# A change to a kernel

A Trainium2 kernel in raw Bass. Each change is traced through the code before it is run; then its result is given, and at the end why.

## The inputs

From the reference program:

~~~python
kernel_name = 'mk_conv_seq_d2_conv_nchw512_56f4fe'
~~~

The reference program's inputs, by name, type and shape:

~~~text
x: float32 [4, 512, 64, 64]
L0_conv_wq: float32 [512, 512]
L0_conv_wk: float32 [512, 512]
L0_conv_wv: float32 [512, 512]
L0_conv_dw_kernel: float32 [1536, 1, 5, 5]
L0_conv_pw_kernel: float32 [1536, 8, 1, 1]
L0_conv_proj_kernel: float32 [512, 1024, 1, 1]
L0_conv_bn_gamma: float32 [512]
L0_conv_bn_beta: float32 [512]
L0_conv_bn_mean: float32 [512]
L0_conv_bn_var: float32 [512]
L1_conv_w_branch: float32 [4, 128, 512]
L1_conv_b_branch: float32 [4, 128]
L1_conv_bn_gamma: float32 [4, 128]
L1_conv_bn_beta: float32 [4, 128]
L1_conv_w_att1: float32 [64, 512]
L1_conv_b_att1: float32 [64]
L1_conv_w_att2: float32 [512, 64]
L1_conv_b_att2: float32 [512]
L1_conv_w_fuse: float32 [512, 512]
L1_conv_b_fuse: float32 [512]
L1_conv_ln_gamma: float32 [512]
L1_conv_ln_beta: float32 [512]
~~~

## The kernel

This version passes the check below. Parts that the changes do not touch are left out, as marked.

~~~python
from contextlib import ExitStack
import concourse.bass as bass
from concourse import mybir
F32 = mybir.dt.float32
ALU = mybir.AluOpType
ACT = mybir.ActivationFunctionType
AX_X = mybir.AxisListType.X
P = 128
B, C, H, W = 4, 512, 64, 64
N = H * W
KT = C // P
HD = 8
HEADS = C // HD
HS = 4
SH = HEADS // HS
CH = 512
NCH = N // CH
CR = CH // W
KS = 5
HALO = KS // 2
TS = 4
# ... lines 22 to 24 left out
TO = H // TS
TT = TO * TO
# ... lines 27 to 29 left out
M = HD * PL
# ... lines 31 to 33 left out
SKIP = TN * PL % P
TURNS = BLOCKS // 4
NG = 3 * HEADS
PARTS = [(0, TG // 2), (TG // 2, 3 * TG // 4), (3 * TG // 4, TG)]
IT = B * HS
TILES = 2 * HS
EPS_ATT, EPS_BN, EPS_LN, EPS_GRAD = 1e-15, 1e-5, 1e-6, 1e-8
# ... lines 41 to 47 stand in the diff
    with ExitStack() as ctx:
        def sb(name, shape):
            return ctx.enter_context(nc.sbuf_tensor(name, shape, F32))
        def sem(name):
            return ctx.enter_context(nc.semaphore(name))
# ... lines 53 to 57 left out
        zeros = sb("zeros", [P, KT * W2])
# ... lines 59 to 62 left out
        stored = sem("prep_stored")
# ... lines 64 to 66 left out
        with nc.Block() as block:
            @block.sync
            def _(sp):
                sp.dma_start(dw_sb[:, :], io["dwT"]).then_inc(loaded, 16)
                sp.dma_start(pw_sb[:, :], io["pwT"]).then_inc(loaded, 16)
                sp.dma_start(sel_sb[:, :, :, :].rearrange("k r o p -> k (r o p)"), io["tap_sel"]).then_inc(loaded, 16)
                sp.dma_start(rep_sb[:, :], io["row_rep"]).then_inc(loaded, 16)
                sp.wait_ge(zeroed, 1)
                for b in range(B):
                    for row in (0, H2 - 1):
                        sp.dma_start(dram["x2"][b].rearrange("m p n -> p m n")[:, :, row * W2:(row + 1) * W2],
                                     zeros[:, 0:KT * W2].rearrange("p (m w) -> p m w", w=W2)).then_inc(stored, 16)
                sp.wait_ge(copied, NP + 3)
                for hs in range(HS):
                    sp.dma_start(dram["taps"][hs],
                                 taps_sb[:, hs * 3 * SH:(hs + 1) * 3 * SH, :].rearrange("p g t -> p (g t)")).then_inc(stored, 16)
                sp.wait_ge(stored, 16 * (2 * B + HS))
            @block.tensor
            def _(pe):
                pe.wait_ge(loaded, 64)
                for n in range(NP):
                    if n >= 8:
                        pe.wait_ge(copied, n - 7)
                    for i in range(2):
                        a, b, oy, ox = points[2 * n + i]
                        cols = [(dx, dx - TS * b + ox) for dx in range(KS) if 0 <= dx - TS * b + ox < TS]
                        for dx, rx in cols:
                            last = nc.tensor.matmul(banks[n % 8][:, i * NG:(i + 1) * NG], sel_sb[:, rx, TS * a + oy, :],
                                                    dw_sb[:, :].rearrange("k (g d) -> k g d", d=KS)[:, :, dx],
                                                    start=(dx == cols[0][0]), stop=(dx == cols[-1][0]))
                    last.then_inc(product, 1)
                for n in range(3):
                    pe.wait_ge(copied, NP + n - 7)
                    nc.tensor.matmul(banks[(NP + n) % 8][:, 0:PC], rep_sb[:, :],
                                     pw_sb[:, n * PC:(n + 1) * PC], start=True, stop=True).then_inc(product, 1)
            @block.vector
            def _(dve):
                nc.vector.memset(zeros[:, :], 0.0).then_inc(zeroed, 1)
                for n in range(NP):
                    dve.wait_ge(product, n + 1)
                    nc.vector.tensor_copy(taps_sb[:, :, 2 * n:2 * n + 2],
                                          banks[n % 8][:, 0:2 * NG].rearrange("p (n g) -> p g n", g=NG)).then_inc(copied, 1)
                for n in range(3):
                    dve.wait_ge(product, NP + n + 1)
                    nc.vector.tensor_copy(
                        taps_sb[:, n * NG // 3:(n + 1) * NG // 3, NTAP:GT],
                        banks[(NP + n) % 8][:, 0:PC].rearrange("p (g o) -> p g o", o=HD)).then_inc(copied, 1)
def attention(nc, banks, io, dram):
    with ExitStack() as ctx:
        def sb(name, shape):
            return ctx.enter_context(nc.sbuf_tensor(name, shape, F32))
        def sem(name):
            return ctx.enter_context(nc.semaphore(name))
        XR = 2
        x_sb = sb("x_sb", [P, XR, KT, CH])
        w_sb = sb("w_sb", [P, KT, 3, P])
# ... lines 123 to 140 left out
        const_loaded = sem("att_const_loaded")
# ... lines 142 to 169 left out
        T_Q, T_K, T_V = range(3)
        FIRST_TURN = NCH
        WRITES = len(PARTS)
        KEY_BANK, VALUE_BANK, SCORE_BANK = banks[3], banks[4], banks[5]
# ... lines 174 to 197 left out
        with nc.Block() as block:
# ... lines 199 to 440 left out
            def _(dve):
# ... lines 442 to 505 left out
                pairs(dve, first, steady, final)
            @block.gpsimd
            def _(pool):
                with pool.Fori(0, IT) as it:
                    with pool.Fori(0, SH // 2) as jj:
                        for par in range(2):
                            pool.wait_ge(taps_loaded, 16 * (it + 1))
                            pool.wait_ge(head_done[par], START + SH // 2 * it + jj)
                            for t in range(3):
                                g = taps[:, :, :].rearrange("p (j t) n -> p j t n", t=3)[:, 2 * jj + par, t, :]
                                tap = g[:, 0:NTAP].rearrange("p (d r) -> p d r", r=PL)[:, :, None, :].to_broadcast(
                                    [P, len(SHIFTS), HD, PL])
                                point = g[:, NTAP:GT][:, None, :, None].to_broadcast([P, len(SHIFTS), HD, PL])
# ... lines 519 to 634 stand in the diff
            return ctx.enter_context(nc.sbuf_tensor(name, shape, F32))
        def sem(name):
            return ctx.enter_context(nc.semaphore(name))
        XR = CR + 2
        feat = sb("feat", [P, NE, N])
        xb = sb("xb", [P, KT, XR * W2])
        dx = sb("dx", [P, 2, XR, W])
        side = sb("side", [P, 2, XR, W])
# ... lines 643 to 650 stand in the diff
        w_fuse = sb("w_fuse", [P, KT, C])
        w_image = sb("w_image", [P, KT, C])
        w_att1 = sb("w_att1", [P, KT, HID])
        w_att2 = sb("w_att2", [HID, C])
        b_att1 = sb("b_att1", [HID, 1])
        vec = sb("edge_vec", [P, len(VEC), KT])
        bn_scale = sb("bn_scale", [P, NE])
        bn_shift = sb("bn_shift", [P, NE])
        z_shift = sb("z_shift", [P, KT])
        row_sum = sb("row_sum", [P, KT])
# ... lines 661 to 664 left out
        mean_w = sb("mean_w", [P, P])
        centred = sb("centred", [P, 2, KT, CH])
        square = sb("square", [P, KT, CH])
# ... lines 668 to 675 stand in the diff
        xb_used = [sem(f"xb_used{k}") for k in range(KT)]
        names = ["side", "vert", "dx", "smooth", "diag", "rows", "sobel_v", "sobel_h", "cross",
                 "squares", "sum", "sum_lap", "edges"]
        done = {n: sem(f"{n}_done") for n in names}
        branched = sem("branched")
        feat_ready = sem("feat_ready")
# ... lines 682 to 688 left out
        fused = sem("fused")
        z_evac = [sem(f"z_evac{m}") for m in range(KT)]
        squared = sem("squared")
        var_ready = sem("var_ready")
        std_ready = sem("std_ready")
        rstd_ready = sem("rstd_ready")
        normed = [sem("normed_v"), sem("normed_p")]
        activated = sem("activated")
        out_ready = sem("out_ready")
        x_out_loaded = [sem(f"x_out_loaded{i}") for i in range(2)]
        stored = [sem(f"out_stored{i}") for i in range(2)]
        Z_BANKS, VAR_BANK = banks[4:8], banks[0]
# ... lines 701 to 749 stand in the diff
                            last = nc.tensor.matmul(Z_BANKS[m][:, :], w_image[:, k, m * P:(m + 1) * P],
                                                    feat[:, k, j * CH:(j + 1) * CH], start=(k == 0), stop=(k == KT - 1))
                        last.then_inc(fused, 1)
                def variance(b, j):
                    pe.wait_ge(std_ready, START + NCH * b + j)
                    for m in range(KT):
                        pe.wait_ge(squared, KT * NCH * b + KT * j + m + 1)
# ... lines 757 to 772 stand in the diff
                                                start=(k == 0), stop=(k == KT - 1))
                    last.then_inc(hidden_mm, 1)
                    pe.wait_ge(hidden_ready, b + 1)
                    for m in range(KT):
                        last = nc.tensor.matmul(banks[2][:, m:m + 1], w_att2[:, m * P:(m + 1) * P], hidden[:, 0:1],
                                                start=True, stop=True)
                    last.then_inc(gate_mm, 1)
# ... lines 780 to 807 stand in the diff
                    act.wait_ge(done["sum"], n)
                    nc.scalar.activation(edge[:, s, 0, :].rearrange("p (r w) -> p r w", w=W), sobel_v[:, s, :, :], ACT.Sqrt,
                                         bias=eps[:, 0:1])
                    act.wait_ge(done["sum_lap"], START + n)
                    nc.scalar.activation(edge[:, s, 3, :].rearrange("p (r w) -> p r w", w=W), lap_sq[:, s, :, :], ACT.Sqrt,
                                         bias=eps[:, 1:2]).then_inc(done["edges"], 1)
                def centre(b, j):
                    act.wait_ge(stored[j % 2], 16 * START + 16 * (NCH // 2) * b + 16 * (j // 2))
                    for m in range(KT):
                        act.wait_ge(fused, START + KT * NCH * b + KT * j + m + 1)
                        if m == 0:
                            act.wait_ge(var_ready, START + NCH * b + j)
                        nc.scalar.activation(square[:, m, :], Z_BANKS[m][:, :], ACT.Square,
                                             bias=z_shift[:, m:m + 1]).then_inc(squared, 1)
                        nc.scalar.activation(centred[:, j % 2, m, :], Z_BANKS[m][:, :], ACT.Identity,
                                             bias=z_shift[:, m:m + 1]).then_inc(z_evac[m], 1)
                def finish(b, j):
                    act.wait_ge(var_ready, START + NCH * b + j + 1)
                    act.wait_ge(rstd_ready, START + NCH * b + j)
                    nc.scalar.activation(std[:, :], VAR_BANK[:, :], ACT.Sqrt, bias=eps[:, 2:3]).then_inc(std_ready, 1)
                    for m in range(KT):
# ... lines 829 to 837 stand in the diff
                            if k >= 1:
                                roots(b, j, k - 1)
                        act.wait_ge(branched, START + KT * NCH * b + KT * j + KT)
                        for e in range(NE):
# ... lines 842 to 847 stand in the diff
                    for m in range(KT):
                        nc.scalar.activation(gate[:, m:m + 1], banks[2][:, m:m + 1], ACT.Sigmoid,
                                             bias=v("b_att2")[:, m:m + 1]).then_inc(gate_ready, 1)
                    for j in range(NCH + 1):
                        if j < NCH:
# ... lines 853 to 882 stand in the diff
                    x = xb[:, k, :].rearrange("p (r w) -> p r w", w=W2)
                    dve.wait_ge(xb_loaded[k], 16 * NCH * b + 16 * j + 16)
                    nc.vector.tensor_tensor(dx[:, s, :, :], x[:, :, 2:W2], x[:, :, 0:W], ALU.subtract).then_inc(done["dx"], 1)
                    dve.wait_ge(done["side"], u + 1)
# ... lines 887 to 894 stand in the diff
                    nc.vector.tensor_tensor(sobel_v[:, s, :, :], smooth[:, s, 2:XR, :], smooth[:, s, 0:CR, :],
                                            ALU.subtract).then_inc(done["sobel_v"], 1)
                    dve.wait_ge(done["rows"], u + 1)
# ... lines 898 to 907 stand in the diff
                    nc.vector.reciprocal(rstd[:, :], std[:, :]).then_inc(rstd_ready, 1)
                    dve.wait_ge(rstd_ready, START + NCH * b + j + 1)
                    for m in (0, 2):
                        dve.wait_ge(z_evac[m], START + NCH * b + j + 1)
                        nc.vector.tensor_tensor(centred[:, j % 2, m, :], centred[:, j % 2, m, :], rstd[:, :],
                                                ALU.mult).then_inc(normed[0], 1)
                def residual(b, j):
                    dve.wait_ge(x_out_loaded[j % 2], 16 * (NCH // 2) * b + 16 * (j // 2) + 16)
                    for m in range(KT):
                        dve.wait_ge(activated, KT * NCH * b + KT * j + m + 1)
# ... lines 918 to 927 stand in the diff
                    nc.vector.tensor_scalar(pooled[:, :], row_sum[:, :], 1.0 / N, None, ALU.mult).then_inc(pooled_ready, 1)
                    dve.wait_ge(gate_ready, KT * (b + 1))
                    for k in range(KT):
                        nc.vector.tensor_scalar(w_image[:, k, :], w_fuse[:, k, :], gate[:, k:k + 1], None,
                                                ALU.mult).then_inc(image_ready, 1)
# ... lines 933 to 938 stand in the diff
                    s = k % 2
                    x = xb[:, k, :].rearrange("p (r w) -> p r w", w=W2)
# ... lines 941 to 948 stand in the diff
                    pool.wait_ge(done["squares"], START + n)
# ... lines 950 to 970 stand in the diff
        "tiles": nc.dram_tensor("tiles_dram", [3, P, PL, TN], F32, kind="Internal").ap(),
        "conv_q": nc.dram_tensor("conv_q_dram", [SH, M, TT], F32, kind="Internal").ap(),
        "att": nc.dram_tensor("att_dram", [B, TILES, P, N], F32, kind="Internal").ap(),
        "x2": nc.dram_tensor("x2_dram", [B, KT, P, H2 * W2], F32, kind="Internal").ap(),
    }
    with ExitStack() as ctx:
# ... lines 977 to 983 stand in the diff
           L1_conv_bn_gamma, L1_conv_bn_beta, L1_conv_w_att1, L1_conv_b_att1, L1_conv_w_att2, L1_conv_b_att2,
           L1_conv_w_fuse, L1_conv_b_fuse, L1_conv_ln_gamma, L1_conv_ln_beta):
# ... lines 986 to 1001 left out
    vectors = [a(L0_conv_bn_gamma), a(L0_conv_bn_beta), a(L0_conv_bn_mean), a(L0_conv_bn_var),
               a(L1_conv_b_branch).reshape(C), a(L1_conv_bn_gamma).reshape(C), a(L1_conv_bn_beta).reshape(C),
# ... lines 1004 to 1022 left out
    feeds, io = {}, {}
    for name, value in arrays.items():
        feeds[f"in_{name}"] = np.ascontiguousarray(value)
        io[name] = nc.dram_tensor(f"in_{name}", value.shape, F32, kind="ExternalInput").ap()
# ... lines 1027 to 1030 left out
~~~

## The check

Each version is built for the chip and then run in the instruction-level simulator with its race detector on. The run must end, and the outputs must be finite and agree with the reference within bounds. A version can fail by a data race, a semaphore race, a deadlock, NaN or inf, wrong values, a read of memory that it has not written, or a refusal by the build. The simulator fills memory that was never written with NaN and refuses most reads of bytes that still belong to an earlier tile. The race detector takes semaphore waits and drains, with what follows from them, as order. Queue order serves between TensorE's matmuls and transposes, except in the row-tile case below; on another engine it does not order a compute instruction's write after an earlier compute instruction's read, whatever the distance. It also counts as data races, when nothing orders them, two engines on one PSUM bank and 32-partition quadrant, reads included; two matmuls from different row tiles of one tiling mode into one bank and quadrant; and two Pool instructions in which different Q7 cores both read or both write the same 16 partitions, the cores being counted from each operand's start partition. A wait on an engine's compute instruction covers its earlier compute instructions. Most reads of SBUF or PSUM bytes last written under another tensor's name are refused, padding included.

## Change 1, to the kernel above

~~~diff
--- before.py
+++ after.py
@@ -41,7 +41,7 @@
 NE = 4
 H2, W2 = H + 2, W + 2
 HID = C // 8
-START = 1
+START = 2
 VEC = ["bn0_gamma", "bn0_beta", "bn0_mean", "bn0_var", "b_branch", "bn1_gamma", "bn1_beta",
        "b_att2", "b_fuse", "ln_gamma", "ln_beta"]
 def prepare(nc, banks, io, dram):
@@ -519,116 +519,6 @@
                                 last = nc.gpsimd.tensor_tensor(
                                     toeplitz[:, par, t, :].rearrange("p (d o r) -> p d o r", o=HD, r=PL), tap, point, ALU.mult)
                             last.then_inc(toeplitz_ready, 1)
-def project(nc, banks, io, dram):
-    with ExitStack() as ctx:
-        def sb(name, shape):
-            return ctx.enter_context(nc.sbuf_tensor(name, shape, F32))
-        def sem(name):
-            return ctx.enter_context(nc.semaphore(name))
-        w_sb = sb("proj_w", [P, TILES, C])
-        att = sb("proj_att", [P, 2, TILES, CH])
-        x_sb = sb("proj_x", [P, 2, KT, CH])
-        x2_sb = sb("proj_x2", [P, 2, KT, CR * W2])
-        vec = sb("proj_vec", [P, len(VEC), KT])
-        scale = sb("proj_scale", [P, KT])
-        root = sb("proj_root", [P, KT])
-        shift = sb("proj_shift", [P, KT])
-        eps = sb("proj_eps", [P, 1])
-        const_loaded = sem("proj_const_loaded")
-        set_up = sem("proj_set_up")
-        rooted = sem("proj_rooted")
-        scaled = sem("proj_scaled")
-        att_loaded = [sem(f"att_loaded{i}") for i in range(2)]
-        res_loaded = [sem(f"res_loaded{i}") for i in range(2)]
-        projected = sem("projected")
-        shifted = sem("shifted")
-        summed = [[sem(f"summed{par}{m}") for m in range(KT)] for par in range(2)]
-        x2_written = [sem(f"x2_written{i}") for i in range(2)]
-        CHUNKS = B * NCH
-        def v(name):
-            return vec[:, VEC.index(name), :]
-        with nc.Block() as block:
-            @block.sync
-            def _(sp):
-                for s in x2_written:
-                    sp.sem_inc(s, 16 * START)
-                sp.dma_start(w_sb[:, :, :].rearrange("p t o -> p (t o)"), io["projT"]).then_inc(const_loaded, 16)
-                sp.dma_start(vec[:, :, :].rearrange("p v m -> p (v m)"), io["vec"]).then_inc(const_loaded, 16)
-                def load(i, par):
-                    c = 2 * i + par
-                    n = (c % NCH) * CH
-                    sp.dma_start(att[:, par, :, :], dram["att"][c // NCH].rearrange("t p n -> p t n")[:, :, bass.ds(n, CH)]
-                                 ).then_inc(att_loaded[par], 16)
-                    sp.dma_start(x_sb[:, par, :, :], io["x"][c // NCH].rearrange("(k p) n -> p k n", p=P)[:, :, bass.ds(n, CH)]
-                                 ).then_inc(res_loaded[par], 16)
-                def store(i, par):
-                    c = 2 * i + par
-                    n = (c % NCH) * (CR * W2) + W2
-                    for m in range(KT):
-                        sp.wait_ge(summed[par][m], START + i + 1)
-                    sp.dma_start(dram["x2"][c // NCH].rearrange("m p n -> p m n")[:, :, bass.ds(n, CR * W2)],
-                                 x2_sb[:, par, :, :]).then_inc(x2_written[par], 16)
-                for par in range(2):
-                    load(0, par)
-                with sp.Fori(0, CHUNKS // 2 - 1) as i:
-                    for par in range(2):
-                        store(i, par)
-                        load(i + 1, par)
-                for par in range(2):
-                    store(CHUNKS // 2 - 1, par)
-                for par in range(2):
-                    sp.wait_ge(x2_written[par], 16 * START + 16 * CHUNKS // 2)
-            @block.tensor
-            def _(pe):
-                pe.wait_ge(const_loaded, 32)
-                with pe.Fori(0, CHUNKS // 2) as i:
-                    for par in range(2):
-                        pe.wait_ge(att_loaded[par], 16 * i + 16)
-                        for m in range(KT):
-                            pe.wait_ge(summed[par][m], START + i)
-                            for k in range(TILES):
-                                last = nc.tensor.matmul(banks[KT * par + m][:, :], w_sb[:, k, m * P:(m + 1) * P],
-                                                        att[:, par, k, :], start=(k == 0), stop=(k == TILES - 1))
-                            last.then_inc(projected, 1)
-            @block.scalar
-            def _(act):
-                act.wait_ge(set_up, 1)
-                nc.scalar.activation(root[:, :], v("bn0_var"), ACT.Sqrt, bias=eps[:, 0:1]).then_inc(rooted, 1)
-                act.wait_ge(scaled, 3)
-                with act.Fori(0, CHUNKS // 2) as i:
-                    for par in range(2):
-                        act.wait_ge(res_loaded[par], 16 * i + 16)
-                        for m in range(KT):
-                            nc.scalar.activation(x_sb[:, par, m, :], x_sb[:, par, m, :], ACT.Identity,
-                                                 bias=shift[:, m:m + 1]).then_inc(shifted, 1)
-            @block.vector
-            def _(dve):
-                for s in summed[0] + summed[1]:
-                    dve.sem_inc(s, START)
-                nc.vector.memset(x2_sb[:, :, :, :].rearrange("p a m n -> p (a m n)"), 0.0)
-                nc.vector.memset(eps[:, :], EPS_BN)
-                dve.wait_ge(const_loaded, 32)
-                nc.vector.tensor_copy(shift[:, :], v("bn0_mean")).then_inc(set_up, 1)
-                dve.wait_ge(rooted, 1)
-                nc.vector.reciprocal(scale[:, :], root[:, :]).then_inc(scaled, 1)
-                dve.wait_ge(scaled, 1)
-                nc.vector.tensor_tensor(scale[:, :], scale[:, :], v("bn0_gamma"), ALU.mult).then_inc(scaled, 1)
-                dve.wait_ge(scaled, 2)
-                nc.vector.tensor_tensor(root[:, :], scale[:, :], shift[:, :], ALU.mult).then_inc(rooted, 1)
-                dve.wait_ge(rooted, 2)
-                nc.vector.tensor_tensor(shift[:, :], v("bn0_beta"), root[:, :], ALU.subtract).then_inc(scaled, 1)
-                with dve.Fori(0, CHUNKS // 2) as i:
-                    for par in range(2):
-                        dve.wait_ge(x2_written[par], 16 * START + 16 * i)
-                        for m in range(KT):
-                            c = KT * 2 * i + KT * par + m
-                            dve.wait_ge(shifted, c + 1)
-                            dve.wait_ge(projected, c + 1)
-                            nc.vector.scalar_tensor_tensor(
-                                out=x2_sb[:, par, m, :].rearrange("p (r w) -> p r w", w=W2)[:, :, 1:W + 1],
-                                in0=banks[KT * par + m][:, :].rearrange("p (r w) -> p r w", w=W), scalar=scale[:, m:m + 1],
-                                in1=x_sb[:, par, m, :].rearrange("p (r w) -> p r w", w=W),
-                                op0=ALU.mult, op1=ALU.add).then_inc(summed[par][m], 1)
 def edges(nc, banks, io, dram, out):
     with ExitStack() as ctx:
         def sb(name, shape):
@@ -643,8 +533,6 @@
         smooth = sb("smooth", [P, 2, XR, W])
         sobel_h = sb("sobel_h", [P, 2, CR, W])
         sobel_v = sb("sobel_v", [P, 2, CR, W])
-        lap = sb("lap", [P, 2, CR, W])
-        diag = sb("diag", [P, 2, CR, W])
         lap_sq = sb("lap_sq", [P, 2, CR, W])
         edge = sb("edge", [P, 2, NE, CH])
         w_branch = sb("w_branch", [P, KT, NE, P])
@@ -668,8 +556,23 @@
         std = sb("std", [P, CH])
         rstd = sb("rstd", [P, CH])
         x_out = sb("x_out", [P, 2, KT, CR * W2])
-        eps = sb("edge_eps", [P, 3])
+        w_proj = sb("w_proj", [P, TILES, C])
+        att, x_res, x2_sb = centred, square, x_out[:, 1, :, :]
+        scale = sb("proj_scale", [P, KT])
+        root = sb("proj_root", [P, KT])
+        shift = sb("proj_shift", [P, KT])
+        eps = sb("edge_eps", [P, 4])
         const_loaded = sem("edge_const_loaded")
+        set_up = sem("proj_set_up")
+        rooted = sem("proj_rooted")
+        scaled = sem("proj_scaled")
+        att_loaded = [sem(f"att_loaded{i}") for i in range(2)]
+        att_used = [sem(f"att_used{i}") for i in range(2)]
+        res_loaded = sem("res_loaded")
+        projected = sem("projected")
+        shifted = sem("shifted")
+        summed = sem("summed")
+        x2_written = sem("x2_written")
         ready = sem("edge_const_ready")
         mean_ready = sem("mean_ready")
         xb_loaded = [sem(f"xb_loaded{k}") for k in range(KT)]
@@ -701,49 +604,102 @@
         def v(name):
             return vec[:, VEC.index(name), :]
         def before(b, j, k):
-            return KT * NCH * b + KT * j + max(k - 1, 0)
+            return KT * NCH * b + KT * j + k - 1
+        def images(start, edge_maps, fusion):
+            def chunks(b, p, eng):
+                edge_maps(b, p, 0, True)
+                with eng.Fori(1, NCH) as j:
+                    edge_maps(b, p, j, False)
+                if p is not None:
+                    edge_maps(None, p, None, False)
+            def run(eng):
+                start()
+                chunks(None, 0, eng)
+                with eng.Fori(0, B - 1) as b:
+                    chunks(b, b + 1, eng)
+                    fusion(b, b + 1)
+                chunks(B - 1, None, eng)
+                fusion(B - 1, None)
+            return run
         with nc.Block() as block:
             @block.sync
             def _(sp):
-                for s in stored:
-                    sp.sem_inc(s, 16 * START)
-                for dst, src in ((w_branch[:, :, :, :].rearrange("p k e o -> p (k e o)"), io["branchT"]),
-                                 (w_fuse[:, :, :].rearrange("p k o -> p (k o)"), io["fuseT"]),
-                                 (w_att1[:, :, :].rearrange("p k o -> p (k o)"), io["att1T"]),
-                                 (w_att2[:, :], io["att2T"]), (b_att1[:, :], io["b_att1"]),
-                                 (vec[:, :, :].rearrange("p v m -> p (v m)"), io["vec"])):
-                    sp.dma_start(dst, src).then_inc(const_loaded, 16)
+                def start():
+                    for s in stored:
+                        sp.sem_inc(s, 16 * START)
+                    for dst, src in ((vec[:, :, :].rearrange("p v m -> p (v m)"), io["vec"]),
+                                     (w_proj[:, :, :].rearrange("p t o -> p (t o)"), io["projT"]),
+                                     (w_branch[:, :, :, :].rearrange("p k e o -> p (k e o)"), io["branchT"]),
+                                     (w_fuse[:, :, :].rearrange("p k o -> p (k o)"), io["fuseT"]),
+                                     (w_att1[:, :, :].rearrange("p k o -> p (k o)"), io["att1T"]),
+                                     (w_att2[:, :], io["att2T"]), (b_att1[:, :], io["b_att1"])):
+                        sp.dma_start(dst, src).then_inc(const_loaded, 16)
+                    def load_out(b, j):
+                        sp.dma_start(x_out[:, j % 2, :, :],
+                                     dram["x2"][b].rearrange("m p n -> p m n")[:, :, (CR * j + 1) * W2:(CR * j + 1 + CR) * W2]
+                                     ).then_inc(x_out_loaded[j % 2], 16)
+                def maps(b, p, j, first):
+                    if b is not None:
+                        if first:
+                            sp.wait_ge(x2_written, 16 * NCH * (b + 1))
+                        for k in range(KT):
+                            sp.wait_ge(xb_used[k], START + NCH * b + j)
+                            sp.dma_start(xb[:, k, :], dram["x2"][b][k][:, bass.ds(j * (CR * W2), XR * W2)]
+                                         ).then_inc(xb_loaded[k], 16)
+                    if p is None:
+                        return
+                    if j is not None:
+                        c = NCH * p + j
+                        n = bass.ds(j * CH, CH)
+                        if first and b is not None:
+                            for i in range(2):
+                                sp.wait_ge(stored[i], 16 * START + 16 * (NCH // 2) * b)
+                        for i in range(2):
+                            if not first:
+                                sp.wait_ge(att_used[i], c)
+                            sp.dma_start(att[:, i, :, :], dram["att"][p].rearrange("t p n -> p t n")[:, i * KT:(i + 1) * KT, n]
+                                         ).then_inc(att_loaded[i], 16)
+                    if not first:
+                        last = NCH - 1 if j is None else j - 1
+                        sp.wait_ge(summed, KT * NCH * p + KT * (last + 1) + KT)
+                        sp.dma_start(dram["x2"][p].rearrange("m p n -> p m n")[:, :, bass.ds(last * (CR * W2) + W2, CR * W2)],
+                                     x2_sb).then_inc(x2_written, 16)
+                    if j is not None:
+                        sp.dma_start(x_res[:, :, :], io["x"][p].rearrange("(k p) n -> p k n", p=P)[:, :, n]
+                                     ).then_inc(res_loaded, 16)
                 def load_out(b, j):
                     sp.dma_start(x_out[:, j % 2, :, :],
                                  dram["x2"][b].rearrange("m p n -> p m n")[:, :, (CR * j + 1) * W2:(CR * j + 1 + CR) * W2]
                                  ).then_inc(x_out_loaded[j % 2], 16)
-                with sp.Fori(0, B) as b:
-                    with sp.Fori(0, NCH) as j:
-                        for k in range(KT):
-                            sp.wait_ge(xb_used[k], START + NCH * b + j)
-                            sp.dma_start(xb[:, k, :], dram["x2"][b][k][:, bass.ds(j * (CR * W2), XR * W2)]).then_inc(xb_loaded[k], 16)
-                    for j in range(NCH):
-                        if j < 2:
-                            sp.wait_ge(out_ready, START + KT * NCH * b)
-                            load_out(b, j)
+                def fusion(b, p):
+                    sp.wait_ge(out_ready, START + KT * NCH * b)
+                    load_out(b, 0)
+                    if p is not None:
+                        sp.wait_ge(x2_written, 16 * NCH * (p + 1))
+                    load_out(b, 1)
                     for j in range(NCH):
                         sp.wait_ge(out_ready, START + KT * NCH * b + KT * (j + 1))
                         sp.dma_start(out[b].rearrange("(m p) n -> p m n", p=P)[:, :, j * CH:(j + 1) * CH],
                                      centred[:, j % 2, :, :]).then_inc(stored[j % 2], 16)
                         if j + 2 < NCH:
                             load_out(b, j + 2)
+                images(start, maps, fusion)(sp)
                 for i in range(2):
                     sp.wait_ge(stored[i], 16 * START + 16 * B * NCH // 2)
             @block.tensor
             def _(pe):
-                for s in (branched, fused, var_ready):
-                    pe.sem_inc(s, START)
-                pe.wait_ge(ready, 2)
-                for k in range(KT):
-                    last = nc.tensor.matmul(banks[4][:, 0:1], mean_w[:, :], v("b_fuse")[:, k:k + 1],
-                                            start=(k == 0), stop=(k == KT - 1))
-                last.then_inc(mean_ready, 1)
-                def fuse(b, j):
+                def start():
+                    for s in (branched, fused, var_ready):
+                        pe.sem_inc(s, START)
+                    pe.wait_ge(ready, 2)
+                    for k in range(KT):
+                        last = nc.tensor.matmul(banks[4][:, 0:1], mean_w[:, :], v("b_fuse")[:, k:k + 1],
+                                                start=(k == 0), stop=(k == KT - 1))
+                    last.then_inc(mean_ready, 1)
+                    pe.wait_ge(ready, 5)
+                def fuse(b, p, j):
+                    if p is not None and j == 0:
+                        pe.wait_ge(summed, KT * NCH * (p + 1) + KT)
                     for m in range(KT):
                         pe.wait_ge(z_evac[m], START + NCH * b + j)
                         for k in range(KT):
@@ -757,16 +713,44 @@
                         last = nc.tensor.matmul(VAR_BANK[:, :], mean_w[:, :], square[:, m, :],
                                                 start=(m == 0), stop=(m == KT - 1))
                     last.then_inc(var_ready, 1)
-                with pe.Fori(0, B) as b:
-                    with pe.Fori(0, NCH) as j:
-                        pe.wait_ge(std_ready, START + NCH * b)
+                def project(p, j, step):
+                    c = NCH * p + j
+                    i, ms = step // 2, (0, 1) if step % 2 == 0 else (2, 3)
+                    if step % 2 == 0:
+                        pe.wait_ge(att_loaded[i], 16 * c + 16)
+                    for m in ms:
+                        if i == 0:
+                            pe.wait_ge(summed, KT * c + m + 1)
+                        for k in range(KT):
+                            last = nc.tensor.matmul(Z_BANKS[m][:, :], w_proj[:, i * KT + k, m * P:(m + 1) * P],
+                                                    att[:, i, k, :], start=(i == 0 and k == 0), stop=(i == 1 and k == KT - 1))
+                        if i == 1 and m == ms[0]:
+                            last.then_inc(projected, 1)
+                    if i == 0:
+                        if step % 2:
+                            last.then_inc(att_used[0], 1)
+                    else:
+                        last.then_inc(projected, 1)
+                def maps(b, p, j, first):
+                    if j is None:
+                        return
+                    if b is not None:
+                        if first:
+                            pe.wait_ge(std_ready, START + NCH * b)
+                            if p is not None:
+                                for m in range(KT):
+                                    pe.wait_ge(z_evac[m], START + NCH * b)
                         pe.wait_ge(feat_ready, START + NE * NCH * b + NE * j)
-                        for k in range(KT):
+                    for k in range(KT):
+                        if p is not None:
+                            project(p, j, k)
+                        if b is not None:
                             pe.wait_ge(done["edges"], START + KT * NCH * b + KT * j + k + 1)
                             for e in range(NE):
                                 last = nc.tensor.matmul(banks[e][:, :], w_branch[:, k, e, :], edge[:, k % 2, e, :],
                                                         start=(k == 0), stop=(k == KT - 1))
                             last.then_inc(branched, 1)
+                def fusion(b, p):
                     pe.wait_ge(pooled_ready, b + 1)
                     for k in range(KT):
                         last = nc.tensor.matmul(banks[1][0:HID, 0:1], w_att1[:, k, :], pooled[:, k:k + 1],
@@ -780,28 +764,32 @@
                     pe.wait_ge(image_ready, KT * (b + 1))
                     for j in range(NCH + 1):
                         if j < NCH:
-                            fuse(b, j)
+                            fuse(b, p, j)
                         if j >= 1:
                             variance(b, j - 1)
+                images(start, maps, fusion)(pe)
             @block.scalar
             def _(act):
-                for s in [done["squares"], done["edges"], feat_ready, std_ready] + z_evac:
-                    act.sem_inc(s, START)
-                act.wait_ge(ready, 5)
+                def start():
+                    for s in [done["squares"], done["edges"], feat_ready, std_ready] + z_evac:
+                        act.sem_inc(s, START)
+                    act.wait_ge(set_up, 1)
+                    nc.scalar.activation(root[:, :], v("bn0_var"), ACT.Sqrt, bias=eps[:, 3:4]).then_inc(rooted, 1)
+                    act.wait_ge(scaled, 3)
+                    act.wait_ge(ready, 5)
                 def squares(b, j, k):
                     s = k % 2
                     n = KT * NCH * b + KT * j + k + 1
                     act.wait_ge(branched, START + before(b, j, k))
                     act.wait_ge(done["sum_lap"], START + before(b, j, k))
                     act.wait_ge(done["diag"], n)
-                    nc.scalar.activation(edge[:, s, 2, :].rearrange("p (r w) -> p r w", w=W), diag[:, s, :, :], ACT.Abs)
+                    nc.scalar.activation(edge[:, s, 2, :], edge[:, s, 2, :], ACT.Abs)
                     act.wait_ge(done["sobel_h"], n)
                     nc.scalar.activation(sobel_h[:, s, :, :], sobel_h[:, s, :, :], ACT.Square)
                     nc.scalar.activation(sobel_v[:, s, :, :], sobel_v[:, s, :, :], ACT.Square)
                     act.wait_ge(xb_used[k], START + NCH * b + j + 1)
-                    nc.scalar.activation(lap_sq[:, s, :, :], lap[:, s, :, :], ACT.Square)
-                    nc.scalar.activation(edge[:, s, 1, :].rearrange("p (r w) -> p r w", w=W), lap[:, s, :, :],
-                                         ACT.Abs).then_inc(done["squares"], 1)
+                    nc.scalar.activation(lap_sq[:, s, :, :], edge[:, s, 1, :].rearrange("p (r w) -> p r w", w=W), ACT.Square)
+                    nc.scalar.activation(edge[:, s, 1, :], edge[:, s, 1, :], ACT.Abs).then_inc(done["squares"], 1)
                 def roots(b, j, k):
                     s = k % 2
                     n = KT * NCH * b + KT * j + k + 1
@@ -829,9 +817,10 @@
                         act.wait_ge(normed[m % 2], START + KT // 2 * (NCH * b + j) + m // 2 + 1)
                         nc.scalar.activation(centred[:, j % 2, m, :], centred[:, j % 2, m, :], ACT.Gelu,
                                              scale=v("ln_gamma")[:, m:m + 1], bias=v("ln_beta")[:, m:m + 1]).then_inc(activated, 1)
-                with act.Fori(0, B) as b:
-                    act.wait_ge(fused, START + KT * NCH * b)
-                    with act.Fori(0, NCH) as j:
+                def maps(b, p, j, first):
+                    if b is not None:
+                        if first:
+                            act.wait_ge(fused, START + KT * NCH * b)
                         for k in range(KT + 1):
                             if k < KT:
                                 squares(b, j, k)
@@ -842,6 +831,12 @@
                             nc.scalar.activation(feat[:, e, bass.ds(j * CH, CH)], banks[e][:, :], ACT.Gelu,
                                                  scale=bn_scale[:, e:e + 1], bias=bn_shift[:, e:e + 1],
                                                  accum_out=pool_sum[:, e, bass.ds(j, 1)]).then_inc(feat_ready, 1)
+                    if p is not None and j is not None:
+                        act.wait_ge(res_loaded, 16 * NCH * p + 16 * j + 16)
+                        for m in range(KT):
+                            nc.scalar.activation(x_res[:, m, :], x_res[:, m, :], ACT.Identity,
+                                                 bias=shift[:, m:m + 1]).then_inc(shifted, 1)
+                def fusion(b, p):
                     act.wait_ge(hidden_mm, b + 1)
                     nc.scalar.activation(hidden[:, :], banks[1][0:HID, 0:1], ACT.Gelu, bias=b_att1[:, 0:1]).then_inc(hidden_ready, 1)
                     act.wait_ge(gate_mm, b + 1)
@@ -853,30 +848,44 @@
                             centre(b, j)
                         if j >= 1:
                             finish(b, j - 1)
+                images(start, maps, fusion)(act)
             @block.vector
             def _(dve):
-                for s in [done["cross"], rstd_ready, normed[0], out_ready] + xb_used:
-                    dve.sem_inc(s, START)
-                nc.vector.memset(mean_w[:, :], 1.0 / C).then_inc(ready, 1)
-                nc.vector.memset(eps[:, 0:1], EPS_GRAD)
-                nc.vector.memset(eps[:, 1:2], 2 * EPS_GRAD)
-                nc.vector.memset(eps[:, 2:3], EPS_LN)
-                dve.wait_ge(const_loaded, 96)
-                nc.vector.tensor_scalar(bn_scale[:, :], v("bn1_gamma"), float((1.0 + EPS_BN) ** -0.5), None,
-                                        ALU.mult).then_inc(ready, 1)
-                dve.wait_ge(ready, 2)
-                nc.vector.tensor_tensor(bn_shift[:, :], bn_scale[:, :], v("b_branch"), ALU.mult).then_inc(ready, 1)
-                dve.wait_ge(ready, 3)
-                nc.vector.tensor_tensor(bn_shift[:, :], bn_shift[:, :], v("bn1_beta"), ALU.add).then_inc(ready, 1)
-                dve.wait_ge(mean_ready, 1)
-                nc.vector.tensor_scalar(z_shift[:, :], v("b_fuse"), banks[4][:, 0:1], None, ALU.subtract).then_inc(ready, 1)
-                nc.vector.tensor_reduce(row_sum[:, :], w_fuse[:, :, :], AX_X, ALU.add).then_inc(ready, 1)
-                dve.wait_ge(ready, 6)
-                nc.vector.tensor_scalar(row_sum[:, :], row_sum[:, :], 1.0 / C, None, ALU.mult).then_inc(ready, 1)
-                dve.wait_ge(ready, 7)
-                for k in range(KT):
-                    nc.vector.tensor_scalar(w_fuse[:, k, :], w_fuse[:, k, :], row_sum[:, k:k + 1], None,
-                                            ALU.subtract).then_inc(ready, 1)
+                def start():
+                    for s in [done["cross"], rstd_ready, normed[0], out_ready] + xb_used:
+                        dve.sem_inc(s, START)
+                    nc.vector.memset(mean_w[:, :], 1.0 / C).then_inc(ready, 1)
+                    nc.vector.memset(eps[:, 0:1], EPS_GRAD)
+                    nc.vector.memset(eps[:, 1:2], 2 * EPS_GRAD)
+                    nc.vector.memset(eps[:, 2:3], EPS_LN)
+                    nc.vector.memset(x2_sb, 0.0)
+                    nc.vector.memset(eps[:, 3:4], EPS_BN)
+                    dve.sem_inc(summed, KT)
+                    dve.wait_ge(const_loaded, 112)
+                    nc.vector.tensor_copy(shift[:, :], v("bn0_mean")).then_inc(set_up, 1)
+                    dve.wait_ge(rooted, 1)
+                    nc.vector.reciprocal(scale[:, :], root[:, :]).then_inc(scaled, 1)
+                    dve.wait_ge(scaled, 1)
+                    nc.vector.tensor_tensor(scale[:, :], scale[:, :], v("bn0_gamma"), ALU.mult).then_inc(scaled, 1)
+                    dve.wait_ge(scaled, 2)
+                    nc.vector.tensor_tensor(root[:, :], scale[:, :], shift[:, :], ALU.mult).then_inc(rooted, 1)
+                    dve.wait_ge(rooted, 2)
+                    nc.vector.tensor_tensor(shift[:, :], v("bn0_beta"), root[:, :], ALU.subtract).then_inc(scaled, 1)
+                    nc.vector.tensor_scalar(bn_scale[:, :], v("bn1_gamma"), float((1.0 + EPS_BN) ** -0.5), None,
+                                            ALU.mult).then_inc(ready, 1)
+                    dve.wait_ge(ready, 2)
+                    nc.vector.tensor_tensor(bn_shift[:, :], bn_scale[:, :], v("b_branch"), ALU.mult).then_inc(ready, 1)
+                    dve.wait_ge(ready, 3)
+                    nc.vector.tensor_tensor(bn_shift[:, :], bn_shift[:, :], v("bn1_beta"), ALU.add).then_inc(ready, 1)
+                    dve.wait_ge(mean_ready, 1)
+                    nc.vector.tensor_scalar(z_shift[:, :], v("b_fuse"), banks[4][:, 0:1], None, ALU.subtract).then_inc(ready, 1)
+                    nc.vector.tensor_reduce(row_sum[:, :], w_fuse[:, :, :], AX_X, ALU.add).then_inc(ready, 1)
+                    dve.wait_ge(ready, 6)
+                    nc.vector.tensor_scalar(row_sum[:, :], row_sum[:, :], 1.0 / C, None, ALU.mult).then_inc(ready, 1)
+                    dve.wait_ge(ready, 7)
+                    for k in range(KT):
+                        nc.vector.tensor_scalar(w_fuse[:, k, :], w_fuse[:, k, :], row_sum[:, k:k + 1], None,
+                                                ALU.subtract).then_inc(ready, 1)
                 def stencils(b, j, k):
                     s = k % 2
                     u = KT * NCH * b + KT * j + k
@@ -887,8 +896,9 @@
                     nc.vector.scalar_tensor_tensor(out=smooth[:, s, :, :], in0=x[:, :, 1:W + 1], scalar=2.0, in1=side[:, s, :, :],
                                                    op0=ALU.mult, op1=ALU.add).then_inc(done["smooth"], 1)
                     dve.wait_ge(done["dx"], u + 1)
-                    dve.wait_ge(done["squares"], START + before(b, j, k))
-                    nc.vector.tensor_tensor(diag[:, s, :, :], dx[:, s, 2:XR, :], dx[:, s, 0:CR, :], ALU.subtract).then_inc(done["diag"], 1)
+                    dve.wait_ge(branched, START + before(b, j, k))
+                    maps_of = edge[:, s, :, :].rearrange("p e (r w) -> p e r w", w=W)
+                    nc.vector.tensor_tensor(maps_of[:, 2, :, :], dx[:, s, 2:XR, :], dx[:, s, 0:CR, :], ALU.subtract).then_inc(done["diag"], 1)
                     dve.wait_ge(done["edges"], START + before(b, j, k))
                     nc.vector.tensor_tensor(sobel_h[:, s, :, :], dx[:, s, 2:XR, :], dx[:, s, 0:CR, :], ALU.add).then_inc(done["rows"], 1)
                     dve.wait_ge(done["smooth"], u + 1)
@@ -898,10 +908,10 @@
                     nc.vector.scalar_tensor_tensor(out=sobel_h[:, s, :, :], in0=dx[:, s, 1:XR - 1, :], scalar=2.0,
                                                    in1=sobel_h[:, s, :, :], op0=ALU.mult, op1=ALU.add).then_inc(done["sobel_h"], 1)
                     dve.wait_ge(done["vert"], u + 1)
-                    nc.vector.tensor_tensor(lap[:, s, :, :], lap[:, s, :, :], side[:, s, 1:XR - 1, :], ALU.add).then_inc(done["cross"], 1)
+                    nc.vector.tensor_tensor(maps_of[:, 1, :, :], maps_of[:, 1, :, :], side[:, s, 1:XR - 1, :], ALU.add).then_inc(done["cross"], 1)
                     dve.wait_ge(done["cross"], START + u + 1)
-                    nc.vector.scalar_tensor_tensor(out=lap[:, s, :, :], in0=x[:, 1:XR - 1, 1:W + 1], scalar=-4.0,
-                                                   in1=lap[:, s, :, :], op0=ALU.mult, op1=ALU.add).then_inc(xb_used[k], 1)
+                    nc.vector.scalar_tensor_tensor(out=maps_of[:, 1, :, :], in0=x[:, 1:XR - 1, 1:W + 1], scalar=-4.0,
+                                                   in1=maps_of[:, 1, :, :], op0=ALU.mult, op1=ALU.add).then_inc(xb_used[k], 1)
                 def norm(b, j):
                     dve.wait_ge(std_ready, START + NCH * b + j + 1)
                     dve.wait_ge(normed[1], START + KT // 2 * (NCH * b + j))
@@ -918,10 +928,25 @@
                         y = centred[:, j % 2, m, :].rearrange("p (r w) -> p r w", w=W)
                         nc.vector.tensor_tensor(y, y, x_out[:, j % 2, m, :].rearrange("p (r w) -> p r w", w=W2)[:, :, 1:W + 1],
                                                 ALU.add).then_inc(out_ready, 1)
-                with dve.Fori(0, B) as b:
-                    with dve.Fori(0, NCH) as j:
-                        for k in range(KT):
+                def add_residual(p, last, ms):
+                    c = KT * NCH * p + KT * last
+                    if ms[0] == 0:
+                        dve.wait_ge(x2_written, 16 * NCH * p + 16 * last)
+                    for m in ms:
+                        dve.wait_ge(shifted, c + m + 1)
+                        dve.wait_ge(projected, c + m + 1)
+                        nc.vector.scalar_tensor_tensor(
+                            out=x2_sb[:, m, :].rearrange("p (r w) -> p r w", w=W2)[:, :, 1:W + 1],
+                            in0=Z_BANKS[m][:, :].rearrange("p (r w) -> p r w", w=W), scalar=scale[:, m:m + 1],
+                            in1=x_res[:, m, :].rearrange("p (r w) -> p r w", w=W),
+                            op0=ALU.mult, op1=ALU.add).then_inc(summed, 1)
+                def maps(b, p, j, first):
+                    for k in range(KT):
+                        if b is not None:
                             stencils(b, j, k)
+                        if p is not None and not first and k < 2:
+                            add_residual(p, NCH - 1 if j is None else j - 1, (2 * k, 2 * k + 1))
+                def fusion(b, p):
                     dve.wait_ge(feat_ready, START + NE * NCH * b + NE * NCH)
                     nc.vector.tensor_reduce(row_sum[:, :], pool_sum[:, :, :], AX_X, ALU.add).then_inc(pool_summed, 1)
                     dve.wait_ge(pool_summed, b + 1)
@@ -933,6 +958,7 @@
                     for j in range(NCH):
                         norm(b, j)
                         residual(b, j)
+                images(start, maps, fusion)(dve)
             @block.gpsimd
             def _(pool):
                 def neighbours(b, j, k):
@@ -941,8 +967,8 @@
                     pool.wait_ge(xb_loaded[k], 16 * NCH * b + 16 * j + 16)
                     pool.wait_ge(done["cross"], START + before(b, j, k))
                     nc.gpsimd.tensor_tensor(side[:, s, :, :], x[:, :, 0:W], x[:, :, 2:W2], ALU.add).then_inc(done["side"], 1)
-                    pool.wait_ge(done["squares"], START + before(b, j, k))
-                    nc.gpsimd.tensor_tensor(lap[:, s, :, :], x[:, 0:CR, 1:W + 1], x[:, 2:XR, 1:W + 1], ALU.add).then_inc(done["vert"], 1)
+                    pool.wait_ge(branched, START + before(b, j, k))
+                    nc.gpsimd.tensor_tensor(edge[:, s, 1, :].rearrange("p (r w) -> p r w", w=W), x[:, 0:CR, 1:W + 1], x[:, 2:XR, 1:W + 1], ALU.add).then_inc(done["vert"], 1)
                 def sums(b, j, k):
                     s = k % 2
                     n = KT * NCH * b + KT * j + k + 1
@@ -950,21 +976,25 @@
                     nc.gpsimd.tensor_tensor(sobel_v[:, s, :, :], sobel_v[:, s, :, :], sobel_h[:, s, :, :], ALU.add).then_inc(done["sum"], 1)
                     pool.wait_ge(done["sum"], n)
                     nc.gpsimd.tensor_tensor(lap_sq[:, s, :, :], lap_sq[:, s, :, :], sobel_v[:, s, :, :], ALU.add).then_inc(done["sum_lap"], 1)
-                for s in (done["sum_lap"], normed[1]):
-                    pool.sem_inc(s, START)
-                with pool.Fori(0, B) as b:
-                    with pool.Fori(0, NCH) as j:
-                        for k in range(KT + 1):
-                            if k < KT:
-                                neighbours(b, j, k)
-                            if k >= 1:
-                                sums(b, j, k - 1)
+                def start():
+                    for s in (done["sum_lap"], normed[1]):
+                        pool.sem_inc(s, START)
+                def maps(b, p, j, first):
+                    if b is None:
+                        return
+                    for k in range(KT + 1):
+                        if k < KT:
+                            neighbours(b, j, k)
+                        if k >= 1:
+                            sums(b, j, k - 1)
+                def fusion(b, p):
                     for j in range(NCH):
                         pool.wait_ge(rstd_ready, START + NCH * b + j + 1)
                         for m in (1, 3):
                             pool.wait_ge(z_evac[m], START + NCH * b + j + 1)
                             nc.gpsimd.tensor_tensor(centred[:, j % 2, m, :], centred[:, j % 2, m, :], rstd[:, :],
                                                     ALU.mult).then_inc(normed[1], 1)
+                images(start, maps, fusion)(pool)
 def program(nc, io, out):
     dram = {
         "taps": nc.dram_tensor("taps_dram", [HS, P, 3 * SH * GT], F32, kind="Internal").ap(),
@@ -977,7 +1007,6 @@
         banks = [ctx.enter_context(nc.psum_tensor(f"bank{i}", [P, CH], F32)) for i in range(8)]
         prepare(nc, banks, io, dram)
         attention(nc, banks, io, dram)
-        project(nc, banks, io, dram)
         edges(nc, banks, io, dram, out)
 def kernel(x, L0_conv_wq, L0_conv_wk, L0_conv_wv, L0_conv_dw_kernel, L0_conv_pw_kernel, L0_conv_proj_kernel,
            L0_conv_bn_gamma, L0_conv_bn_beta, L0_conv_bn_mean, L0_conv_bn_var, L1_conv_w_branch, L1_conv_b_branch,
~~~

### Trace

1. The hunks, in order.
- `START` goes from 1 to 2.
- `project` is removed as a separate block.
- In `edges`, `lap` and `diag` go (2 x 4096 B per partition). `w_proj`, `scale`, `root`, `shift` and a wider `eps` come. `att`, `x_res` and `x2_sb` alias `centred`, `square` and `x_out[:, 1]`.
- New semaphores: `set_up`, `rooted`, `scaled`, `att_loaded[2]`, `att_used[2]`, `res_loaded`, `projected`, `shifted`, `summed`, `x2_written`.
- `before` loses its `max`, and `images` becomes the shared loop skeleton.
- Sync: `start`, `maps` and `fusion` load `att`, `x_res` and `xb`, and store x2.
- TensorE: `project(p, j, step)` into banks 4 to 7, interleaved with the branch matmuls.
- ScalarE: shift of `x_res`; Abs and Square now work on `edge`.
- VectorE: setup is merged; stencils write `edge` maps 1 and 2; `add_residual` is added.
- Pool: `neighbours` writes `edge` map 1.
- `program` no longer calls `project`.

2. `START` and `before`. For tile u = KT·NCH·b + KT·j + k the wait is START + u − 1. With START = 2, u = 0 waits for 1 against a preload of 2. At u = 2 it waits for 3, meaning one finished tile, which is tile 0, the earlier holder of slot 0. At u = 4 (j = 1, k = 0) it waits for 5, three tiles done, so tile 2 in slot 0 is done. The two-slot rotation is consistent across j.

3. SBUF space, in bytes per partition. CR = 8 and W2 = 66.
- feat 65536, xb 10560, dx + side + smooth 15360, sobel_h + sobel_v + lap_sq 12288, edge 16384: 120128.
- w_branch, w_fuse and w_image 24576, w_att1 1024, w_att2 2048: 147776.
- mean_w 512, centred 16384, square 8192, std + rstd 4096, x_out 16896, w_proj 16384: 210240.
- Small vectors: b_att1 4, edge_vec 176, bn_scale, bn_shift, z_shift and row_sum 64, scale, root and shift 48, eps 16: 210548.
The Trainium skill's SBUF page gives about 208 KiB usable, leaving about 2300 B. Lines 661 to 664 are left out; the names used elsewhere (`pool_sum`, `pooled`, `hidden`, `gate`) would take a few hundred bytes at most if sized by their uses. No refusal is shown.

4. Setup on VectorE and ScalarE. `eps`, `x2_sb` and `mean_w` are memset, then `dve.wait_ge(const_loaded, 112)` matches seven DMAs of 16. `set_up` rises on the copy to `shift`, and covers the earlier memsets. ScalarE then writes `root`; `rooted` = 1 frees the reciprocal; `scaled` counts 1, 2, 3, with waits between each dependent pair. `root` is rewritten only after `scaled` reaches 2, which follows the reciprocal's read. ScalarE's `scaled >= 3` covers its later reads of `shift`. This closes.

5. Bank 4 during setup. Does the first projection overwrite the mean before VectorE reads it? PE's `start` ends with `pe.wait_ge(ready, 5)`. `ready` counts mean_w, bn_scale, the two bn_shift writes, then z_shift, whose increment is the fifth and is the instruction that reads bank 4. Ordered.

6. First trip, `maps(None, 0, 0, True)`. Sync has c = 0 and `first`, so it skips `att_used`, loads `att[:, 0]` and `att[:, 1]` (`att_loaded[0]` = `att_loaded[1]` = 16) and `x_res` (`res_loaded` = 16). No earlier user of `centred` or `square` exists in this block.
PE runs `project(0, 0, step)` for steps 0 to 3. `summed` was preloaded with KT = 4, so `pe.wait_ge(summed, KT * c + m + 1)` asks 1 to 4 and passes. Steps 0 and 1 use i = 0, start the groups in banks 4 to 7, one group per bank; steps 2 and 3 use i = 1 and complete them. No two groups share a bank, so no `start` clears another's bits.

7. Increments from that trip. Step 0 gives none. Step 1 takes `if step % 2: last.then_inc(att_used[0], 1)`, so `att_used[0]` = 1. Step 2 has i = 1: at m = 0 `projected` = 1; then the tail `else: last.then_inc(projected, 1)` on m = 1 gives 2. Step 3 gives 3 and 4. `projected` is thus right, four per chunk, one per bank.

8. Second trip, sync at j = 1, `first` False, c = 1. The lines are `for i in range(2):` / `if not first:` / `sp.wait_ge(att_used[i], c)`. For i = 0 the wait is `att_used[0] >= 1`, met after step 1, and `att[:, 0]` is reloaded. For i = 1 the wait is `att_used[1] >= 1`. Question: which instruction raises `att_used[1]`? The printed increments of `att_used` are one only, with the literal index 0. The branch for i = 1 raises `projected` instead. No `sem_inc` preloads `att_used`: sync preloads `stored`; PE `branched`, `fused`, `var_ready`; ScalarE `done["squares"]`, `done["edges"]`, `feat_ready`, `std_ready`, `z_evac`; VectorE `done["cross"]`, `rstd_ready`, `normed[0]`, `out_ready`, `xb_used` and `summed`; Pool `done["sum_lap"]` and `normed[1]`.

9. Could a left-out line raise it? `att_used` is a name this diff introduces, and unmarked lines are unchanged from a version in which `edges` had no such name. So `att_used[1]` stays 0 and sync never passes.

10. Effect on the others. Sync never issues the j = 1 load of `att[:, 1]`, the store of chunk 0 or the load of `x_res` for chunk 1. VectorE at j = 1 does `add_residual(0, 0, ...)`: `x2_written >= 0`, `shifted` and `projected` reach 4, and `summed` goes to 8. PE does steps 0 and 1 of chunk 1 (`att_loaded[0]` = 32, `summed` at 5 to 8), then waits for `att_loaded[1] >= 32`, which stays at 16. ScalarE waits for `res_loaded >= 32`. VectorE at j = 2 waits for `x2_written >= 16`. Pool's `maps` returns at once while b is None; in the next stage it waits for `xb_loaded`. Every engine is blocked.

11. Could a race be met before that? In the reached part: the reload of `att[:, 0]` follows `att_used[0]`, raised by the last matmul of step 1, which covers step 0. VectorE reads a bank after `projected`, and PE rewrites that bank only after `summed` for it. ScalarE's in-place shift follows `res_loaded`; VectorE reads it after `shifted`. `x2_sb`'s memset precedes its first write through the `set_up` and `rooted` round trip. Operands are legal: one PSUM input per VectorE instruction and no Pool access to PSUM. No race is found in the reached part.

12. Weighing. The wait on `att_used[1]` at j = 1 of the first image has no incrementer, on any schedule; the run stops there, before any edge map is computed. Faults in later stages could not be reached. The forecast is a hang.

Verdict before the run: it deadlocks (chance of passing: 2 in 100).

### Result

The version deadlocked.

~~~text
DeadlockException: Deadlock detected!
simulate(): machine quiescent with 44 timeline(s) still parked — deadlock:
  core 0 I-3704: parked on SemWait { wait: SyncWait { sync_type: semaphore, id: 151, ant_name: Some("att_loaded1"), wait_mode: sem_ge_reg, wait_value: None, wait_reg: Some("PE_tmp_3670") }, receive_overhead_ns: 29 }
  core 0 I-4575: parked on SemWait { wait: SyncWait { sync_type: semaphore, id: 154, ant_name: Some("res_loaded"), wait_mode: sem_ge_reg, wait_value: None, wait_reg: Some("Activation_tmp_4572") }, receive_overhead_ns: 8 }
[cut]
~~~

## Trying a fix

Step 8 found it: `att_used[1]` is never raised, so PE's I-3704 stays on `att_loaded1` and ScalarE's I-4575 on `res_loaded`; the list of 44 is cut. `projected` already counts those reads. Separately, the in-place Abs lacks order after Square's read.

~~~diff
--- before.py
+++ after.py
@@ -568,5 +568,5 @@
         scaled = sem("proj_scaled")
         att_loaded = [sem(f"att_loaded{i}") for i in range(2)]
-        att_used = [sem(f"att_used{i}") for i in range(2)]
+        att_used = sem("att_used")
         res_loaded = sem("res_loaded")
         projected = sem("projected")
@@ -657,5 +657,5 @@
                         for i in range(2):
                             if not first:
-                                sp.wait_ge(att_used[i], c)
+                                sp.wait_ge((att_used, projected)[i], (c, KT * c)[i])
                             sp.dma_start(att[:, i, :, :], dram["att"][p].rearrange("t p n -> p t n")[:, i * KT:(i + 1) * KT, n]
                                          ).then_inc(att_loaded[i], 16)
@@ -729,5 +729,5 @@
                     if i == 0:
                         if step % 2:
-                            last.then_inc(att_used[0], 1)
+                            last.then_inc(att_used, 1)
                     else:
                         last.then_inc(projected, 1)
@@ -789,10 +789,11 @@
                     nc.scalar.activation(sobel_v[:, s, :, :], sobel_v[:, s, :, :], ACT.Square)
                     act.wait_ge(xb_used[k], START + NCH * b + j + 1)
-                    nc.scalar.activation(lap_sq[:, s, :, :], edge[:, s, 1, :].rearrange("p (r w) -> p r w", w=W), ACT.Square)
-                    nc.scalar.activation(edge[:, s, 1, :], edge[:, s, 1, :], ACT.Abs).then_inc(done["squares"], 1)
+                    nc.scalar.activation(lap_sq[:, s, :, :], edge[:, s, 1, :].rearrange("p (r w) -> p r w", w=W),
+                                         ACT.Square).then_inc(done["squares"], 1)
                 def roots(b, j, k):
                     s = k % 2
                     n = KT * NCH * b + KT * j + k + 1
                     act.wait_ge(done["sum"], n)
+                    nc.scalar.activation(edge[:, s, 1, :], edge[:, s, 1, :], ACT.Abs)
                     nc.scalar.activation(edge[:, s, 0, :].rearrange("p (r w) -> p r w", w=W), sobel_v[:, s, :, :], ACT.Sqrt,
                                          bias=eps[:, 0:1])
~~~

Before chunk c, `projected` reaches KT * c only with the previous chunk's last matmul, so the reload of `att[:, 1]` follows every read. The Abs of `edge` map 1 now follows `done["sum"]`, which follows `done["squares"]` on Square; `done["edges"]` still covers it for TensorE. Counts and space stay level. The remaining risk is a hidden fault in the image stages that the first run never reached. Chance of passing: 83 in 100.

The patched version passed the check.

The run confirms that the patched version ends and agrees with the reference; it was not run on a chip. Waiting on `projected` cures the deadlock and adds no more order than the reload needs. The Abs hunk goes beyond that fault. No run reported "lacks order" as a race or tested the hunk alone, so no run proves it. It rests on the printed check: queue order on ScalarE does not order a write after an earlier read, and change 1 has no wait between Square's read of `edge` map 1 and the in-place Abs.

## Why change 1 failed

The deciding rule, from the code, is that a wait above zero needs increments or a preload that can still reach its count. In the removed `project`, `load(i + 1, par)` followed `store(i, par)`, whose `summed[par][m]` waits all had increments. The repair may count `projected` because the Trainium skill's TensorE page says that matmuls complete in program order. A chip would hang too (not run); the skill's page on hangs names unsatisfiable semaphore waits.

The trace in hindsight. Steps 8 and 10 decided it, and both hold: the first found the wait without an increment, the second the two parked waits that the message prints. Step 3 left lines 661 to 664 unseen; the build did reach simulation, so the space doubt is settled. Step 9 rested on the diff marking for unseen lines, and the message agrees with it. The later stages were not reached in the failing version; the patched version ran through them and passed.

To carry over. When a change adds an indexed set of semaphores and waits on every index in a loop, find the increment or preload for each index separately, above all where the incrementing branch uses a literal index.
